# A change to a kernel

A Trainium2 kernel in raw Bass. Each change is traced through the code before it is run; then its result is given, and at the end why.

## The inputs

From the reference program:

~~~python
kernel_name = 'mk_seq_preln_d4_jaxref_r8_9a0b2e'
~~~

The reference program's inputs, by name, type and shape:

~~~text
L0_attn_x: float32 [4, 512, 128]
L0_attn_in_proj_w: float32 [2176, 128]
L0_attn_conv_w: float32 [1024, 1, 4]
L0_attn_conv_b: float32 [1024]
L0_attn_A_param: float32 [16, 64, 64]
L0_attn_ln_w: float32 [1024]
L0_attn_ln_b: float32 [1024]
L0_attn_out_proj_w: float32 [128, 1024]
L0_ffn_W_r: float32 [128, 128]
L0_ffn_W_k: float32 [128, 128]
L0_ffn_W_v: float32 [128, 128]
L0_ffn_mu_r: float32 [128]
L0_ffn_mu_k: float32 [128]
L1_attn_ln_g: float32 [128]
L1_attn_ln_b: float32 [128]
L1_attn_W_in: float32 [128, 512]
L1_attn_conv_w: float32 [256, 1, 4]
L1_attn_conv_b: float32 [256]
L1_attn_W_xproj: float32 [256, 40]
L1_attn_W_dt: float32 [8, 256]
L1_attn_b_dt: float32 [256]
L1_attn_A_log: float32 [256, 16]
L1_attn_D: float32 [256]
L1_attn_W_out: float32 [256, 128]
L1_ffn_Wr: float32 [8, 128]
L1_ffn_W1: float32 [8, 128, 512]
L1_ffn_b1: float32 [8, 512]
L1_ffn_W2: float32 [8, 512, 128]
L1_ffn_b2: float32 [8, 128]
L2_attn_qkv_w: float32 [384, 128]
L2_attn_proj_w: float32 [128, 128]
L2_attn_alpha_log: float32 [16]
L2_attn_beta_log: float32 [16]
L2_ffn_w1_w: float32 [512, 128]
L2_ffn_w1_s: float32 [512]
L2_ffn_w2_w: float32 [512, 128]
L2_ffn_w2_s: float32 [512]
L2_ffn_h1_w: float32 [512, 512]
L2_ffn_h1_s: float32 [512]
L2_ffn_h2_w: float32 [512, 512]
L2_ffn_h2_s: float32 [512]
L2_ffn_w3_w: float32 [128, 512]
L2_ffn_w3_s: float32 [128]
L3_attn_W_in: float32 [128, 512]
L3_attn_W_A: float32 [256, 16]
L3_attn_W_B: float32 [256, 16]
L3_attn_W_C: float32 [256, 16]
L3_attn_W_out: float32 [256, 128]
L3_attn_norm_w: float32 [256]
L3_ffn_Wg: float32 [128, 8]
L3_ffn_w_gate: float32 [8, 128, 512]
L3_ffn_b_gate: float32 [8, 512]
L3_ffn_w_up: float32 [8, 128, 512]
L3_ffn_b_up: float32 [8, 512]
L3_ffn_w_down: float32 [8, 512, 128]
L3_ffn_b_down: float32 [8, 128]
~~~

## The kernel

This version passes the check below. Parts that the changes do not touch are left out, as marked.

~~~python
from contextlib import ExitStack
import concourse.bass as bass
from concourse import mybir
F32 = mybir.dt.float32
F32R = mybir.dt.float32r
BF16 = mybir.dt.bfloat16
U32 = mybir.dt.uint32
I32 = mybir.dt.int32
ALU = mybir.AluOpType
ACT = mybir.ActivationFunctionType
AX = mybir.AxisListType
P = 128
T = 512
NC = T // P
NS = 2
NB = 4
ROUNDS = NB // NS
PAD = 3
NE = 8
PAIR = 2
NBLK = PAIR * 2 * T // P + NE - 1
NGRP = (NBLK + 3) // 4
# ... lines 23 to 47 left out
POFF = {}
_n = 0
for _k, _w in PCOLS:
    POFF[_k] = (_n, _w)
    _n += _w
PTOT = _n
CCOLS = [("ident", P), ("tri", T), ("iota8", NE), ("token", PAIR * NC), ("second", NC), ("spare", NBLK), ("blocks", NBLK + 1), ("limits", PAIR * NC), ("pick", 32),
         ("pos", T), ("m_ref", REF + 64), ("mod128", P), ("mod64", P)]
COFF = {}
_n = 0
for _k, _w in CCOLS:
    COFF[_k] = (_n, _w)
    _n += _w
CTOT = _n
OFF_RECT = [0, 0, P, 3 * P]
OFF_D0 = 6 * P
OFF_D1 = OFF_D0 + T
NKEY = OFF_D1 + T
OFF_MT = [0, 512, 896, 1152]
NMT = 1280
# ... lines 68 to 78 stand in the diff
def members(m, i):
    return 1 if (m, i % NS) == (0, 0) else PAIR
def blocks_of(m, i):
    return members(m, i) * 2 * T // P + NE - 1
def groups_of(m, i):
    return (blocks_of(m, i) + 3) // 4
def visits(m, i, own=True):
# ... lines 86 to 133 stand in the diff
    def __init__(self, sems, base, total, before):
        self.sems, self.base, self.total, self.before = sems, base, total, before
    def __getitem__(self, i):
        return self.sems[i % NS]
    def at(self, i, k):
        return self.before(i) + self.base + (self.total[i % NS] if k == -1 else k + 1)
# ... lines 140 to 149 stand in the diff
    for k in turns("sp"):
        if met[k] < len(labels[k]):
            label = labels[k][met[k]]
            if label and label[2][0] == "w":
                order.append((label[0], label[1], int(label[2][1:])))
        met[k] += 1
    return order
def network(nc, x_d, w_d, p_d, c_d, sel_d, a_d, e1_d, e3_d, r8_d, xs_d, ys_d, out_d, layers=NLAYERS):
    ctx = ExitStack()
    def sb(name, shape, dt=F32):
        return ctx.enter_context(nc.sbuf_tensor(name, shape, dt))
    def sem(name):
        return ctx.enter_context(nc.semaphore(name))
    with ctx:
        W = sb("weights", [P, WTOT])
        PR = sb("params", [P, PTOT])
        CN = sb("consts", [P, COFF["pos"][0]])
# ... lines 167 to 172 left out
        XT = [sb(f"xT{s}", [P, PAD + T]) for s in range(NS)] * ROUNDS
        BIG1 = [sb(f"big1_{s}", [P, 8, T]) for s in range(NS)] * ROUNDS
        big2 = [sb(f"big2_{s}", [P, 16 * ROW]) for s in range(NS)] * ROUNDS
        BIG2 = [b[:, 0:4 * T].rearrange("p (k n) -> p k n", k=4) for b in big2]
        MT = [sb(f"mt{s}", [P, NMT]) for s in range(NS)] * ROUNDS
        KEY = [sb(f"key{s}", [P, NKEY]) for s in range(NS)] * ROUNDS
        XN = [KEY[s][:, 0:T].rearrange("p (c n) -> p c n", c=NC) for s in range(NB)]
        PARTS = sb("qkv_parts", [P, 2, 3, T], F32R)
        QSPL = [sb(f"q128_{s}", [96, T]) for s in range(NS)] * ROUNDS
        Q128 = [q[0:N0, :] for q in QSPL]
        BT = [sb(f"bT{s}", [N0, T]) for s in range(NS)] * ROUNDS
        UP = [sb(f"up{s}", [P, 2, PAD + T]) for s in range(NS)] * ROUNDS
        cv = [sb(f"cv{s}", [P, 2 * NC * ROW]) for s in range(NS)] * ROUNDS
# ... lines 186 to 188 left out
        XR = [[cv[s][:, h * NC * ROW:(h + 1) * NC * ROW].rearrange("p (c n) -> p c n", c=NC) for h in range(PAIR)]
# ... lines 190 to 200 left out
        nhalf = sb("nhalf", [P, PAIR * NC])
        ones = sb("ones", [P, 1])
        sc = sb("setup_cols", [P, 17])
        stat = [sb(f"stat{s}", [P, PAIR * NC * 6]) for s in range(NS)] * ROUNDS
        mv = [sb(f"mv{s}", [P, PAIR * NC, 2]) for s in range(NS)] * ROUNDS
        ve = [sb(f"ve{s}", [P, PAIR * NC]) for s in range(NS)] * ROUNDS
        rstd = [sb(f"rstd{s}", [P, PAIR * NC]) for s in range(NS)] * ROUNDS
# ... lines 208 to 210 left out
        negr = [sb(f"negr{s}", [N3, 8]) for s in range(NS)] * ROUNDS
# ... lines 212 to 215 left out
        YS = [MT[s][:, 0:2 * T].rearrange("p (g n) -> p g n", g=2) for s in range(NB)]
        SG = [KEY[s][:, 0:2 * T].rearrange("p (g n) -> p g n", g=2) for s in range(NB)]
        YG = [[UP[s][:, :, PAD:PAD + T], YS[s]] for s in range(NB)]
        def small(s, at, n, rows=P):
            return KEY[s][0:rows, 2 * T + at:2 * T + at + n]
        def early(s, at, n, rows=P):
            return KEY[s][0:rows, at:at + n]
        class Routing:
            def __init__(self, m, s):
                self.n = c2 = members(m, s) * NC
                self.blocks = nb = blocks_of(m, s)
# ... lines 227 to 230 left out
                self.posu = small(s, 272, 2 * c2).bitcast(U32)
# ... lines 232 to 238 left out
        routing = [[Routing(m, s) for s in range(NS)] * ROUNDS for m in range(2)]
# ... lines 240 to 242 left out
        whof = [early(s, 272, 24, 1) for s in range(NB)]
        trib = sb("tri_bf16", [P, P], BF16)
        oneb = sb("one_bf16", [P, 1], BF16)
        in_sem = {n: sem(f"in_{n}") for n in ("p", "c", "pos", "tables", "selr", "sel", "r8", "a")}
        wsem = [sem(f"in_w{i}") for i in range(4)]
        setup_dve = sem("setup_dve")
        setup_act = sem("setup_act")
        setup_pe = sem("setup_pe")
        known = sem("known")
        go = {e: sem(f"go_{e}") for e in ("pe", "act", "dve", "pool")}
        general_ended = sem("general_ended")
        stored = sem("stored")
        x_in = [sem(f"x_in{i}") for i in range(NB)]
        ring_in = [sem(f"ring_in{i}") for i in range(RING)]
        expert_out = [sem(f"expert_out_stream{s}") for s in range(NS)]
        first_rows = [[sem(f"first_rows{s}_{h}") for h in range(PAIR)] for s in range(NS)] * ROUNDS
        pool_own = sem("pool_own")
        scattered = [sem(f"scattered{s}") for s in range(NS)] * ROUNDS
        gathered = [[[sem(f"gathered{s}_{h}_{r}") for r in range(2)] for h in range(PAIR)] for s in range(NS)] * ROUNDS
        xg_in = [[sem(f"xg_in{s}_{g}") for g in range(NGRP)] for s in range(NS)] * ROUNDS
        ys_out = [[sem(f"ys_out{s}_{g}") for g in range(2)] for s in range(NS)] * ROUNDS
        setup_pool = sem("setup_pool")
        setup_fill = sem("setup_fill")
        zeroed = sem("scratch_zeroed")
        FILLED = 16 * sum(len(tables) for tables in xs_d)
        dve_own = sem("dve_own")
        act_own = sem("act_own")
        g_dma, g_row, g_ps, g_sum = (sem(f"g_{n}") for n in ("dma", "row", "ps", "sum"))
        stage_sems = {(e, n, s): sem(f"{e}_stage{n}_stream{s}")
                      for e, m in (("pe", 9), ("act", 7), ("dve", 9), ("pool", 4)) for n in range(m) for s in range(NS)}
        raised = {}
        now = [-1]
        nth = {}
        in_general = [False]
        def layer_begins():
            now[0] += 1
            nth.clear()
        def S(engine, *total):
            total = total * NS if len(total) == 1 else total
            n = nth.get(engine, 0)
            nth[engine] = n + 1
            layer = now[0]
            raised[engine, n, layer] = total
            def before(i):
                if in_general[0]:
                    return 0
                play = PLAYS[i % NS]
                return sum(raised.get((engine, n, l), (0,) * NS)[i % NS] for l, _ in play[:play.index((layer, i // NS))])
            return Signal([stage_sems[engine, n, s] for s in range(NS)], 0, total, before)
# ... lines 292 to 353 left out
        class Moe:
            def __init__(self, gated):
                layer_begins()
                m = int(gated)
                each = [members(m, s) for s in range(NS)]
                groups = [groups_of(m, s) for s in range(NS)]
                blocks = [blocks_of(m, s) for s in range(NS)]
                self.n = Norm(samples=each)
                x_done.append(S("dve", *each))
                self.lg = S("pe", *each)
                self.rk = S("pe", 1)
                self.tr = S("pe", *groups)
                self.up = S("pe", *[n * (1 + m) for n in blocks])
                self.dn = S("pe", *blocks)
                self.ex = S("act", 1)
                self.gt = S("act", *groups)
                self.act = S("act", *blocks)
                self.sh = S("dve", 1)
# ... lines 372 to 378 stand in the diff
        layer_begins()
        n4 = Norm()
        x_done.append(S("dve", 1))
        a_p = S("pe", 3)
        a_r = S("pe", 3 * NB0)
        a_red = S("pe", NB0)
        a_y = S("pe", 1)
        a_ks = S("act", NB0)
        a_hi = S("act", 3)
        a_f = S("dve", 3)
        a_lo = S("dve", 3)
        a_kv = S("dve", NB0)
        a_cum = S("dve", NB0)
        a_qk = S("dve", NB0)
        a_o = S("dve", 1)
        layer_begins()
        n5 = Norm()
# ... lines 396 to 429 left out
        def pr(name, j=0, n=1):
            o, _ = POFF[name]
# ... lines 432 to 444 left out
        def whole(programs, s):
            for layer, r in PLAYS[s]:
                if layer in programs:
                    yield from programs[layer](r * NS + s)
# ... lines 449 to 455 left out
        def first_block_general(eng, name, program, own=None):
            eng.wait_ge(zeroed, FILLED)
            in_general[0] = True
            for r in range(ROUNDS):
                if own:
                    own[0] = 0
                for s in STREAMS:
                    for _ in program(r * NS + s):
                        pass
                if name != "pool":
# ... lines 466 to 468 left out
                    continue
# ... lines 470 to 477 left out
            if own:
                own[0] = 0
        @block.sync
        def _(sp):
            sp.dma_start(BIG1[1][:, 0, :], a_d).then_inc(in_sem["a"], 16)
            sp.dma_start(PR[:], p_d).then_inc(in_sem["p"], 16)
            kept, staged = COFF["pos"][0], COFF["m_ref"][0]
            sp.dma_start(CN[:], c_d[:, 0:kept]).then_inc(in_sem["c"], 16)
            for i in STREAMS:
                sp.dma_start(X[i][:], x_d[i]).then_inc(x_in[i], 16)
            sp.dma_start(SETUP[0:N0, 0:CTOT - staged], c_d[0:N0, staged:CTOT]).then_inc(in_sem["tables"], 16)
            sp.dma_start(W[:, cuts[0]:cuts[1]], w_d[:, cuts[0]:cuts[1]]).then_inc(wsem[0], 16)
            sp.wait_ge(wsem[0], 16)
            sp.dma_start(rden[:], c_d[:, kept:staged]).then_inc(in_sem["pos"], 16)
            sp.dma_start(R8[:], r8_d).then_inc(in_sem["r8"], 16)
            sp.dma_start(STAGE, sel_d[:, 0:2 * NB0 * P]).then_inc(in_sem["selr"], 16)
            for i in range(NS, NB):
                sp.dma_start(X[i][:], x_d[i]).then_inc(x_in[i], 16)
            sp.wait_ge(setup_fill, 1)
            for k in STREAMS:
                for table in xs_d[k]:
                    flat = table.rearrange("(p b) n -> p (b n)", p=P)
                    sp.dma_start(flat, FILL[:, 0:table.shape[0] // P * ROW]).then_inc(zeroed, 16)
            sp.wait_ge(zeroed, FILLED)
            loads = expert_loads()
            def moe_loads(m):
# ... lines 504 to 509 stand in the diff
                        if label[0] == "w":
                            q = loads.index((m, s, n))
                            if n == 0:
                                sp.wait_ge(g.eb[s], g.eb.at(s, 0))
                            if q >= RING:
                                pm, pi, pb = loads[q - RING]
                                sp.wait_ge(moe[pm].y[pi], moe[pm].y.at(pi, pb))
                            e = sp.value_load(whoi[s][0:1, n:n + 1], min_val=0, max_val=NE - 1)
                            src = (e3_d if m else e1_d)[bass.ds(e, 1)].rearrange("o p n -> p (o n)")
# ... lines 519 to 534 stand in the diff
                        for r in range(2):
                            lo = (PAIR * r + h) * T
                            sp.dma_start(YG[s][h][:, r, :].rearrange("p (c n) -> p c n", c=NC),
                                         ys_d[s % NS][lo:lo + T].rearrange("(c p) n -> p c n", p=P))\
                                .then_inc(gathered[s][h][r], 16)
                    for r in range(PAIR * m):
                        yield
                        sp.wait_ge(x_done[layers - 1][s], x_done[layers - 1].at(s, r))
                        sp.dma_start(out_d[r * NS + s], X[r * NS + s][:]).then_inc(stored, 16)
                return layer
            walk("sp", {3: moe_loads(0), 7: moe_loads(1)})
            sp.wait_ge(stored, 16 * NB)
        @block.gpsimd
        def _(pool):
            own = [0]
            def power(s, after, done, samples=1):
                yield
                pool.wait_ge(after[s], after.at(s, 0))
                n = samples * NC
                pool.tensor_tensor(rstd[s][:, 0:n], ve[s][:, 0:n], nhalf[:, 0:n], ALU.pow).then_inc(done[s], 1)
            def ln(n, s, samples=1):
                yield from power(s, n.var, n.rs, samples)
            def state_space(general):
                def layer(s):
                    yield from ln(n0, s)
                    if general:
# ... lines 561 to 575 left out
                return layer
            def mamba(s):
                yield from ln(n2o, s)
                yield from ln(n2, s)
                for n in range(NM):
                    yield
                    pool.wait_ge(m_bs[s], m_bs.at(s, n))
                    if n == 0:
                        pool.wait_ge(m_mix[s], m_mix.at(s, 2))
                    else:
                        pool.wait_ge(m_scan[s], m_scan.at(s, 4 * n - 2))
                    pool.tensor_tensor(BIG2[s][:, 1, :], BIG1[s][:, 3, :], MT[s][:, 0:T], ALU.mult).then_inc(m_d1[s], 1)
            def plain(layer):
                return lambda s: ln(norms[layer], s)
            def experts(m):
                def layer(s):
                    g = moe[m]
# ... lines 593 to 607 stand in the diff
                                    pool.tensor_tensor(marks, marks, cn("second"), ALU.add).then_inc(pool_own, 1)
                                    pool.wait_ge(pool_own, own[0])
# ... lines 610 to 616 stand in the diff
                            pool.wait_ge(g.y[s], g.y.at(s, b if last else b + 3))
                        half, cols = b // 4 % 2, slice(b % 4 * P, (b % 4 + 1) * P)
                        pool.indirect_dma_start(ys_d[s % NS], bass.IndirectOffsetOnAxis(ap=goal[s][:, b:b + 1], axis=0),
                                                YS[s][:, half, cols], None).then_inc(ys_out[s][half], 16)
                return layer
            def last_scan(s):
                yield from ln(n6, s)
                yield from power(s, s_var, s_rs)
            pool.memset(FILL, 0.0).then_inc(setup_pool, 1)
            pool.wait_ge(known, 3)
            alike = pool.value_load(flag[0:1, 0:1], min_val=0, max_val=1)
            with pool.If(alike == 0):
                first_block_general(pool, "pool", state_space(True))
            walk("pool", dict(enumerate([state_space(False), plain(1), mamba, experts(0), plain(4), plain(5), last_scan,
                                         experts(1)])))
        @block.scalar
        def _(act):
            own = [0]
            def step(ins):
                own[0] += 1
                ins.then_inc(act_own, 1)
                act.wait_ge(act_own, own[0])
            def setup():
                act.wait_ge(in_sem["p"], 16)
                act.activation(sc[0:N0, 0:1], pr("a0")[0:N0], ACT.Exp).then_inc(setup_act, 1)
# ... lines 642 to 667 left out
            def state_space(general):
# ... lines 669 to 704 left out
                def layer(s):
# ... lines 706 to 728 left out
                return layer
# ... lines 730 to 784 left out
            def slots_turned(g, s, k):
                blocks = min(4, blocks_of(moe.index(g), s) - 4 * k)
# ... lines 787 to 790 left out
                act.activation(XGT[s][:, k % 4, 0:blocks * P], bank(s, 2 + k % 2)[:, 0:blocks * P], ACT.Copy)\
                    .then_inc(g.gt[s], 1)
            loads = expert_loads()
            def experts(m):
                def layer(s):
                    g = moe[m]
                    yield from turned(g.n, s)
                    if members(m, s) == PAIR:
# ... lines 799 to 802 left out
                    for b in range(blocks_of(m, s)):
                        for k in GROUPS_AT.get(b, ()):
                            if k < groups_of(m, s):
# ... lines 806 to 813 left out
                        for k in range(4):
                            cols = slice(k * P, (k + 1) * P)
                            if m:
                                last = act.activation(SG[s][:, b % 2, cols], bank(s, 0)[:, cols], ACT.Silu,
                                                      bias=bias[:, k:k + 1])
                            else:
                                last = act.activation(HID[s][:, b % 4, cols], bank(s, b % 2)[:, cols], ACT.Gelu,
                                                      bias=bias[:, k:k + 1])
                        last.then_inc(g.act[s], 1)
                return layer
# ... lines 824 to 895 left out
            with act.If(alike == 0):
                first_block_general(act, "act", state_space(True), own)
            decay_tables()
            walk("act", dict(enumerate([state_space(False), feed_forward, mamba, experts(0), attention, ternary,
                                        last_scan, experts(1)])))
        @block.vector
        def _(dve):
            own = [0]
            def step(ins):
                own[0] += 1
                ins.then_inc(dve_own, 1)
                dve.wait_ge(dve_own, own[0])
# ... lines 908 to 969 left out
            def norm(n, s, *pairs):
                for h, (src, dst) in enumerate(pairs):
# ... lines 972 to 977 left out
                for h, (src, dst) in enumerate(pairs):
                    for c in range(NC):
                        j = h * NC + c
                        last = dve.tensor_scalar(dst[:, c, :], src[:, c, :], mv[s][:, j, 0:1],
                                                 rstd[s][:, j:j + 1], ALU.subtract, ALU.mult)
                    last.then_inc(n.done[s], 1)
            def after_previous(layer, s):
                at = PLAYS[s % NS].index((layer, s // NS))
                if at and not in_general[0]:
                    before, r = PLAYS[s % NS][at - 1]
                    dve.wait_ge(x_done[before][s], x_done[before].at(r * NS + s % NS, -1))
            def layer_norm(layer, s):
                yield
                if not layer:
                    dve.wait_ge(x_in[s], 16)
                after_previous(layer, s)
                yield from norm(norms[layer], s, (X[s], XH[s]))
            def pair_norm(layer, s):
                yield
                after_previous(layer, s)
# ... lines 998 to 1004 stand in the diff
                step(dve.tensor_scalar(v[:, j, :], u[:, j, PAD:PAD + T], pr(*wcol(3)), pr(*bcol), ALU.mult, ALU.add))
                step(dve.scalar_tensor_tensor(v[:, j, :], u[:, j, 2:2 + T], pr(*wcol(2)), v[:, j, :], ALU.mult, ALU.add))
                step(dve.scalar_tensor_tensor(v[:, j, :], u[:, j, 1:1 + T], pr(*wcol(1)), v[:, j, :], ALU.mult, ALU.add))
                return dve.scalar_tensor_tensor(v[:, j, :], u[:, j, 0:T], pr(*wcol(0)), v[:, j, :], ALU.mult, ALU.add)
            def masked_scores(s, ready_, done):
                for k in range(4):
                    n = T - k * P
                    yield
                    dve.wait_ge(ready_[s], ready_.at(s, k))
                    dve.tensor_tensor(MT[s][:, OFF_MT[k]:OFF_MT[k] + n], bank(s, k)[:, k * P:T], cn("tri")[:, 0:n],
                                      ALU.mult).then_inc(done[s], 1)
            def add_x(s, src, done=None):
                ins = dve.tensor_tensor(X[s][:, :, :], X[s][:, :, :], src, ALU.add)
                if done is None:
                    step(ins)
                else:
                    ins.then_inc(done[s], 1)
            def state_space(general):
# ... lines 1023 to 1035 left out
                def scan_general(s):
# ... lines 1037 to 1039 left out
                    for j in range(NB0):
# ... lines 1041 to 1052 left out
                        with dve.Fori(0, N0) as n:
                            dve.tensor_scalar(rows[0:N0, 0:T], BT[s][:, :], ident[0:N0, bass.ds(n, 1)], None, ALU.mult)
                            dve.tensor_scalar(rows[0:N0, T:2 * T], Q128[s][:, :], ident[0:N0, bass.ds(n, 1)], None, ALU.mult)
# ... lines 1056 to 1059 left out
                            dve.tensor_tensor_scan(h[:, 1, :], decay[:, bass.ds(n + j * N0, 1)].broadcast_to([P, T]),
# ... lines 1061 to 1075 left out
                def layer(s):
# ... lines 1077 to 1119 left out
                return layer
# ... lines 1121 to 1194 left out
            def route(m, s):
                g, v = moe[m], routing[m][s]
                c2, nb = v.n, v.blocks
                for h in range(members(m, s)):
# ... lines 1199 to 1224 left out
                dve.tensor_tensor(v.past, ends[0:1].unsqueeze(1).broadcast_to([1, nb, NE]),
                                  cn("blocks", 1)[:, 0:nb].unsqueeze(2).broadcast_to([1, nb, NE]), ALU.is_le)
                step(dve.tensor_tensor(first, ends, used, ALU.subtract))
                dve.tensor_reduce(whof[s][:, 0:nb], v.past, AX.X, ALU.add)
                step(dve.tensor_scalar(first, first, float(P), -1.0, ALU.mult, ALU.add))
                dve.tensor_scalar(whoi[s][:, 0:nb], whof[s][:, 0:nb], NE - 1.0, None, ALU.min).then_inc(g.eb[s], 1)
                step(dve.tensor_tensor(v.place[:, 0], ranks, first.unsqueeze(1).broadcast_to([P, c2, NE]), ALU.add))
                dve.tensor_tensor(v.place[:, 1], v.place[:, 0], v.oneh[:, 1], ALU.mult)
                step(dve.tensor_tensor(v.place[:, 0], v.place[:, 0], v.oneh[:, 0], ALU.mult))
                step(dve.tensor_reduce(v.posf, v.place.rearrange("p r c e -> p (r c) e"), AX.X, ALU.add))
                dve.tensor_copy(v.posu, v.posf).then_inc(g.pos[s], 1)
                yield
                dve.wait_ge(g.ex[s], g.ex.at(s, 0))
                step(dve.tensor_reduce(v.mass[:, 0, :], v.shifted[:, :, 0:2] if m else v.shifted, AX.X, ALU.add))
                step(dve.reciprocal(v.mass[:, 1, :], v.mass[:, 0, :]))
                step(dve.tensor_tensor(v.top[:, :, 0:2], v.shifted[:, :, 0:2],
                                       v.mass[:, 1, :].unsqueeze(2).broadcast_to([P, c2, 2]), ALU.mult))
            loads = expert_loads()
# ... lines 1243 to 1251 stand in the diff
                yield
# ... lines 1253 to 1259 stand in the diff
            def gated_sum(m, s):
                for h in range(members(m, s)):
# ... lines 1262 to 1268 stand in the diff
                        if r == 0:
                            step(last)
                        else:
                            last.then_inc(x_done[7 if m else 3][s], 1)
            def experts_gelu(s):
                yield from pair_norm(3, s)
                yield from route(0, s)
                for b in range(blocks_of(0, s)):
                    yield from result(0, s, b)
                yield from gated_sum(0, s)
            def experts_silu(s):
                g = moe[1]
                yield from pair_norm(7, s)
                yield from route(1, s)
                for b in range(NBLK):
                    bias = ring[:, loads.index((1, s, b)) % RING, 1540:1544]
                    yield
# ... lines 1286 to 1289 left out
                    for k in range(4):
                        cols = slice(k * P, (k + 1) * P)
                        last = dve.scalar_tensor_tensor(HID[s][:, b % 4, cols], bank(s, 1)[:, cols], bias[:, k:k + 1],
                                                        SG[s][:, b % 2, cols], ALU.add, ALU.mult)
# ... lines 1294 to 1389 left out
            with dve.If(alike == 0):
                first_block_general(dve, "dve", state_space(True), own)
            walk("dve", dict(enumerate([state_space(False), feed_forward, mamba, experts_gelu, attention, ternary,
                                        last_scan, experts_silu])))
        @block.tensor
        def _(pe):
# ... lines 1396 to 1403 left out
            def by_token(s, k, lhs, rhs, blocks):
                for c in range(NC):
                    for b in range(blocks):
                        last = pe.matmul(bank4(s, k)[:, c, :], lhs(b, c), rhs(b), start=(b == 0), stop=(b == blocks - 1))
# ... lines 1408 to 1420 left out
            def state_space(general):
# ... lines 1422 to 1490 left out
                def layer(s):
# ... lines 1492 to 1524 left out
                return layer
# ... lines 1526 to 1605 left out
            def turn_slots(g, s, k):
                m = moe.index(g)
                yield
                pe.wait_ge(xg_in[s][k], 16 * sum(groups_of(*v) > k for v in visits(m, s)))
# ... lines 1610 to 1615 left out
                for b in range(min(4, blocks_of(m, s) - 4 * k)):
                    last = pe.transpose(bank4(s, 2 + k % 2)[:, b, :], XG[s][:, k % 4, b * ROW:b * ROW + P], ident)
                last.then_inc(g.tr[s], 1)
            def down(m, s, b):
# ... lines 1620 to 1626 left out
                group = {0: 2, 1: 3, 4: 4, 9: 5}.get(b, NGRP)
                if group < groups_of(m, s):
                    pe.wait_ge(g.gt[s], g.gt.at(s, group))
# ... lines 1630 to 1633 left out
            def experts(m, name):
                def layer(s):
                    g = moe[m]
                    for h in range(members(m, s)):
# ... lines 1638 to 1642 left out
                    for b in range(blocks_of(m, s)):
                        for k in GROUPS_AT.get(b, ()):
                            if k < groups_of(m, s):
# ... lines 1646 to 1664 left out
                    yield from down(m, s, blocks_of(m, s) - 1)
                return layer
            def attention(s):
# ... lines 1668 to 1678 left out
                for b in range(NB0):
                    for k, (src, m, free) in enumerate(((1, b, a_ks), (2, NB0 + b, a_kv), (0, b, a_qk))):
# ... lines 1681 to 1696 left out
            def ternary(s):
                yield from turn(n5, s)
                for j in range(4):
                    for r, name in enumerate(("t_w1", "t_w2")):
# ... lines 1701 to 1774 left out
            walk("pe", dict(enumerate([state_space(False), feed_forward, mamba, experts(0, "r1"), attention, ternary,
                                       last_scan, experts(1, "r3")])))
def layout(i):
    import numpy as np
    f = {k: np.asarray(v) for k, v in i.items()}
    blocks = lambda a: np.concatenate([a[k * P:(k + 1) * P] for k in range(a.shape[0] // P)], 1)
    cols = lambda v: np.ascontiguousarray(v.reshape(-1, P).T)
    wx = f["L1_attn_W_xproj"]
    bc = wx[:, 8:40]
    t4 = lambda a: blocks(a.T)
    gap = np.zeros((2 * P, 16), np.float32)
    hk = {
        "l0_in": f["L0_attn_in_proj_w"].T,
        "l0_out": blocks(f["L0_attn_out_proj_w"].T),
        "f0_r": f["L0_ffn_W_r"].T, "f0_k": f["L0_ffn_W_k"].T, "f0_v": f["L0_ffn_W_v"].T,
        "m_in": f["L1_attn_W_in"],
        "m_x": blocks(np.concatenate([bc, bc, bc, wx[:, 0:8]], 1)), "m_out": blocks(f["L1_attn_W_out"]),
# ... lines 1792 to 1794 left out
        "s_abc": blocks(np.concatenate([x for k in "ABC" for x in (f["L3_attn_W_" + k], gap)], 1)),
        "s_out": blocks(f["L3_attn_W_out"]), "r3": f["L3_ffn_Wg"],
    }
    wts = np.concatenate([hk[k] for k, _ in WCOLS], 1)
    tap = lambda a: a[:, 0, :].reshape(-1, P, 4).transpose(1, 0, 2).reshape(P, -1)
    a0 = f["L0_attn_A_param"][0, 0]
    pk = {
        "conv0_w": tap(f["L0_attn_conv_w"]), "conv0_b": cols(f["L0_attn_conv_b"]), "lnw": cols(f["L0_attn_ln_w"]),
        "lnb": cols(f["L0_attn_ln_b"]), "mu_r": cols(f["L0_ffn_mu_r"]), "mu_k": cols(f["L0_ffn_mu_k"]),
        "g1": cols(f["L1_attn_ln_g"]), "b1g": cols(f["L1_attn_ln_b"]), "conv1_w": tap(f["L1_attn_conv_w"]),
        "conv1_b": cols(f["L1_attn_conv_b"]), "b_dt": cols(f["L1_attn_b_dt"]),
        "alog": f["L1_attn_A_log"].reshape(2, P, NM).transpose(1, 0, 2).reshape(P, 32), "dm": cols(f["L1_attn_D"]),
        "w1_s": cols(f["L2_ffn_w1_s"]), "w2_s": cols(f["L2_ffn_w2_s"]),
        "h1_s": cols(f["L2_ffn_h1_s"]), "h2_s": cols(f["L2_ffn_h2_s"]), "normw": cols(f["L3_attn_norm_w"]),
# ... lines 1809 to 1812 left out
    prm = np.concatenate([pk[k] for k, _ in PCOLS], 1)
    row = lambda v: np.broadcast_to(np.asarray(v, np.float32), (P, len(v)))
    t = np.arange(T)
    ck = {
# ... lines 1817 to 1819 left out
        "iota8": row(np.arange(NE)), "token": np.arange(P)[:, None] + P * np.arange(PAIR * NC)[None, :],
        "second": row([PAIR * T] * NC), "spare": PAIR * 2 * T + np.arange(P * NBLK).reshape(P, NBLK), "blocks": row(np.arange(NBLK + 1)), "limits": row(np.arange(PAIR * NC) * P),
        "pick": (np.arange(P)[:, None] % 32 == np.arange(32)[None, :]).astype(np.float32),
    }
    cst = np.concatenate([np.asarray(ck[k], np.float32) for k, _ in CCOLS], 1)
# ... lines 1825 to 1830 left out
    w1, w2 = f["L1_ffn_W1"], f["L1_ffn_W2"]
# ... lines 1832 to 1834 left out
    x4 = lambda a: a.reshape(4, NC, P, P)
    return {
        "x": x4(f["L0_attn_x"]).transpose(0, 2, 1, 3), "w": wts, "p": prm, "c": cst, "sel": sel,
        "a": f["L0_attn_A_param"].reshape(NB0, P, N0).transpose(1, 0, 2).reshape(P, NB0 * N0),
        "e1": np.concatenate([w1, fold(w2), percol(f["L1_ffn_b1"]), perrow(f["L1_ffn_b2"])], 2),
# ... lines 1840 to 1843 left out
def build(nc, arrays, layers=NLAYERS):
# ... lines 1845 to 1847 left out
    xs = [[nc.dram_tensor(f"slots{s}_{m}_{i}_dram", (blocks_of(m, i) * P, ROW), F32, kind="Internal").ap()
           for m, i in visits(1, s)] for s in range(NS)]
    ys = [nc.dram_tensor(f"results{s}_dram", (PAIR * 2 * T + NBLK * P, P), F32, kind="Internal").ap() for s in range(NS)]
    network(nc, d["x"], d["w"], d["p"], d["c"], d["sel"], d["a"], d["e1"], d["e3"], d["r8"], xs, ys,
            out.rearrange("b (c p) n -> b p c n", c=NC), layers)
def kernel(**inputs):
# ... lines 1854 to 1860 left out
    return r.results[0]["out_0_dram"]
~~~

## The check

Each version is built for the chip and then run in the instruction-level simulator with its race detector on. The run must end, and the outputs must be finite and agree with the reference within bounds. A version can fail by a data race, a semaphore race, a deadlock, NaN or inf, wrong values, a read of memory that it has not written, or a refusal by the build. The simulator fills memory that was never written with NaN and refuses most reads of bytes that still belong to an earlier tile.

## Change 1, to the kernel above

~~~diff
--- before.py
+++ after.py
@@ -68,11 +68,13 @@
 RING = 4
 ROW = P + 1
 EW = (1024 + 4 + P, 1536 + 8 + P)
-SP_MOE = ["w0", "w1", "x0", "x1", "x2", "x3", "w2", "w3", "x4", "w4", "w5", "w6", "x5", "w7", "w8", "w9",
-          "w10", "w11", "w12", "w13", "w14", "w15", "w16", "w17", "w18", "w19", "w20", "w21", "w22"]
+SP_MOE = ["w0", "w1", "x0", "x1", "x2", "x3", "w2", "w3", "x4", "w4", "w5", "w6", "x5", "w7", "y0", "w8", "w9", "w10",
+          "w11", "y1", "w12", "w13", "w14", "w15", "y2", "w16", "w17", "w18", "w19", "y3", "w20", "w21", "w22", "y4", "y5"]
+SP_LAST = ["w0", "w1", "x0", "x1", "x2", "x3", "w2", "w3", "x4", "w4", "w5", "w6", "x5", "w7", "w8", "w9",
+           "w10", "w11", "w12", "w13", "w14", "w15", "w16", "w17", "w18", "w19", "w20", "w21", "w22"]
 GROUPS_AT = {1: (2, 3), 5: (4,), 10: (5,)}
-SP_ALONE = ["w0", "w1", "x0", "x1", "x2", "x3", "w2", "w3", "w4", "w5", "w6", "w7", "w8", "w9", "w10", "w11",
-            "w12", "w13", "w14"]
+SP_ALONE = ["w0", "w1", "x0", "x1", "x2", "x3", "w2", "w3", "w4", "w5", "w6", "w7", "y0", "w8", "w9", "w10", "w11", "y1",
+            "w12", "w13", "w14", "y2", "y3"]
 FRONT, BACK = (0, 1, 2), (4, 5, 6)
 PLAYS = [[(k, r) for r in range(ROUNDS) for k in (*FRONT, 3, *BACK)] + [(7, 0)],
          [(k, r) for r in range(ROUNDS) for k in FRONT] + [(3, 0)] + [(k, r) for r in range(ROUNDS) for k in BACK] + [(7, 0)]]
@@ -86,48 +88,52 @@
     play = PLAYS[i % NS]
     upto = play.index((7 if m else 3, i // NS)) + own
     return [(int(k == 7), r * NS + i % NS) for k, r in play[:upto] if k in (3, 7)]
+def sends(m, i):
+    return m * (i % NS)
 def stores(m, i, half, own=True):
-    return sum(sum(b // 4 % 2 == half for b in range(blocks_of(*v))) for v in visits(m, i, own))
+    return sum(sum(b // 4 % 2 == half and (sends(*v) or b % 4 == 0) for b in range(blocks_of(*v))) for v in visits(m, i, own))
+def returns(m, i, h):
+    return sum((16 if sends(*v) else 64) * (members(*v) > h) for v in visits(m, i))
 RUNS = {
     "pe": [
         1, 1, 1, 1, 1, 1, 12, 5, 2, 3, 2, 3, 1, 1, 3, 2, 1, 2, 2, 2, 2, 5, 3, 2, 2, 5, 27, 1, 3, 1, 4, 1, 4,
         6, 2, 10, 1, 11, 1, 10, 1, 1, 3, 5, 5, 1, 4, 1, 1, 1, 4, 2, 4, 2, 4, 3, 8, 4, 8, 4, 8, 4, 8, 4, 8,
-        4, 6, 4, 2, 4, 2, 4, 1, 15, 2, 1, 4, 3, 5, 4, 3, 1, 3, 2, 6, 1, 6, 1, 5, 14, 2, 6, 4, 1, 1, 4, 4, 2,
-        4, 2, 4, 1, 1, 2, 5, 1, 1, 1, 1, 17, 1, 11, 1, 10, 2, 1, 3, 1, 1, 4, 10, 1, 2, 1, 3, 1, 4, 1, 1, 1,
-        10, 4, 3, 1, 7, 4, 4, 4, 1, 8, 2, 4, 2, 3, 1, 4, 1, 1, 1, 3, 1, 5, 2, 3, 8, 4, 4, 5, 2, 3, 2, 1, 2,
-        3, 1, 1, 4, 3, 4, 1, 3, 5, 46, 5, 1, 1, 1, 3, 1, 2, 2, 4, 9, 3, 4, 2, 4, 3, 4, 3, 4, 2, 4, 4, 4, 3,
-        4, 2, 4, 3, 4, 3, 4, 2, 4, 3, 4, 3, 4, 1, 4, 1, 1, 1, 1, 5, 1, 26, 2, 1, 1, 1, 8, 3, 3, 2, 4, 1, 5,
-        1, 3, 2, 2, 1, 3, 4, 1, 1, 1, 3, 1, 21, 1, 2, 1, 3, 5, 1, 7, 1, 2, 1, 5, 2, 5, 1, 7, 1, 1, 1, 1, 1,
-        6, 1, 1, 1, 3, 3, 34, 2, 1, 7, 1, 2, 1, 5, 2, 5, 1, 7, 1, 1, 1, 1, 1, 9, 1, 1, 2, 2, 1, 3, 1, 30, 4,
-        1, 2, 1, 3, 2, 3, 1, 8, 1, 1, 1, 2, 1, 7, 1, 1, 2, 1, 1, 2, 1, 41, 75],
+        4, 6, 4, 2, 4, 1, 1, 1, 3, 1, 12, 2, 4, 3, 4, 2, 4, 3, 2, 3, 1, 4, 1, 4, 1, 1, 1, 2, 8, 1, 4, 6, 2,
+        3, 9, 2, 4, 4, 1, 1, 2, 6, 1, 1, 1, 1, 17, 1, 11, 1, 10, 2, 1, 8, 1, 1, 1, 3, 2, 2, 1, 7, 1, 2, 1,
+        3, 2, 2, 1, 8, 4, 3, 1, 5, 4, 3, 4, 3, 3, 1, 1, 5, 3, 2, 1, 2, 4, 1, 8, 2, 4, 2, 3, 1, 4, 1, 1, 1,
+        3, 1, 5, 2, 3, 8, 4, 4, 3, 4, 1, 2, 1, 5, 3, 2, 1, 2, 1, 33, 1, 10, 2, 1, 5, 1, 2, 1, 1, 2, 1, 1, 8,
+        1, 1, 1, 3, 1, 2, 1, 1, 1, 5, 9, 3, 4, 2, 4, 3, 4, 3, 4, 2, 4, 3, 4, 3, 4, 1, 27, 2, 1, 5, 1, 2, 1,
+        3, 1, 20, 1, 1, 5, 1, 5, 1, 6, 1, 2, 2, 3, 2, 4, 1, 1, 1, 3, 2, 3, 1, 1, 25, 1, 1, 1, 4, 5, 1, 26,
+        2, 1, 1, 1, 1, 7, 1, 1, 1, 2, 2, 5, 1, 11, 1, 2, 1, 2, 1, 6, 1, 1, 1, 7, 2, 1, 7, 1, 2, 1, 6, 2, 7,
+        1, 7, 1, 1, 1, 1, 1, 9, 1, 1, 2, 2, 1, 3, 1, 30, 7, 1, 2, 1, 3, 2, 5, 1, 9, 1, 3, 1, 5, 1, 8, 1, 2,
+        1, 1, 1, 2, 1, 6, 1, 22, 75],
     "act": [
         1, 1, 1, 1, 1, 1, 9, 3, 2, 2, 1, 1, 2, 2, 3, 1, 4, 2, 1, 3, 1, 1, 1, 3, 3, 3, 2, 3, 3, 1, 2, 9, 7,
-        2, 1, 4, 1, 2, 2, 3, 10, 1, 2, 1, 1, 1, 1, 3, 2, 1, 1, 1, 2, 2, 3, 2, 1, 1, 2, 2, 3, 1, 3, 2, 3, 1,
-        3, 2, 3, 1, 3, 2, 3, 1, 3, 2, 3, 1, 3, 2, 3, 7, 2, 12, 2, 3, 6, 3, 2, 1, 1, 2, 8, 11, 1, 2, 2, 3, 1,
-        4, 1, 2, 1, 5, 1, 2, 1, 3, 1, 4, 2, 8, 1, 3, 5, 6, 1, 2, 1, 2, 2, 1, 1, 5, 2, 3, 1, 8, 1, 1, 4, 3,
-        4, 6, 2, 5, 1, 1, 9, 3, 1, 3, 2, 1, 1, 2, 3, 1, 3, 2, 3, 2, 1, 1, 12, 3, 11, 3, 1, 3, 5, 2, 10, 3,
-        3, 1, 1, 1, 5, 2, 3, 2, 1, 1, 5, 2, 3, 1, 1, 1, 5, 2, 3, 1, 1, 1, 5, 2, 3, 1, 3, 1, 1, 4, 1, 7, 8,
-        2, 2, 1, 4, 1, 2, 1, 3, 6, 1, 1, 3, 1, 4, 5, 2, 2, 1, 2, 1, 2, 3, 1, 1, 3, 1, 1, 8, 3, 5, 2, 2, 1,
-        2, 1, 2, 5, 3, 8, 3, 1, 2, 4, 1, 2, 1, 1, 1, 1, 3, 2, 3, 2, 1, 1, 14, 29],
+        2, 1, 4, 1, 2, 2, 3, 10, 1, 2, 1, 1, 2, 1, 2, 2, 1, 1, 1, 2, 2, 3, 2, 1, 1, 2, 2, 3, 1, 3, 2, 3, 1,
+        3, 2, 3, 1, 3, 2, 3, 1, 3, 2, 3, 1, 3, 2, 3, 7, 2, 12, 2, 3, 3, 1, 1, 5, 7, 1, 1, 1, 1, 9, 2, 2, 1,
+        1, 1, 12, 1, 2, 2, 3, 1, 1, 1, 2, 1, 2, 2, 8, 3, 1, 1, 2, 3, 1, 1, 5, 1, 10, 4, 6, 1, 1, 1, 2, 1, 3,
+        1, 8, 1, 1, 4, 3, 4, 6, 2, 5, 1, 1, 9, 3, 1, 3, 15, 1, 2, 1, 4, 1, 10, 1, 2, 6, 1, 1, 2, 5, 1, 1, 5,
+        1, 1, 1, 1, 1, 1, 1, 7, 2, 3, 1, 1, 1, 5, 2, 3, 1, 1, 1, 5, 2, 3, 1, 21, 6, 1, 1, 1, 5, 11, 1, 1, 1,
+        2, 1, 2, 1, 2, 1, 1, 5, 1, 1, 3, 1, 8, 1, 4, 5, 1, 4, 4, 2, 2, 4, 2, 3, 5, 2, 2, 2, 2, 1, 2, 5, 3,
+        8, 6, 5, 2, 2, 1, 1, 2, 1, 3, 2, 5, 1, 1, 1, 1, 1, 8, 29],
     "dve": [
         1, 1, 1, 1, 1, 1, 5, 1, 7, 2, 1, 3, 4, 1, 1, 1, 1, 1, 1, 3, 1, 4, 2, 1, 3, 2, 1, 4, 4, 1, 1, 2, 1,
         1, 2, 1, 2, 1, 1, 2, 2, 2, 1, 1, 3, 1, 3, 1, 7, 1, 4, 1, 1, 1, 3, 1, 2, 2, 3, 1, 2, 1, 3, 1, 2, 2,
         3, 1, 2, 1, 3, 1, 2, 2, 3, 1, 2, 1, 3, 1, 2, 2, 3, 1, 2, 1, 3, 1, 2, 2, 3, 1, 2, 1, 3, 1, 2, 2, 3,
-        1, 2, 1, 3, 1, 1, 3, 1, 2, 1, 2, 1, 1, 1, 4, 1, 1, 2, 19, 1, 7, 3, 4, 2, 1, 1, 2, 1, 2, 1, 1, 3, 1,
-        4, 2, 2, 1, 1, 1, 4, 5, 2, 1, 2, 1, 2, 1, 2, 3, 2, 1, 1, 2, 2, 1, 3, 1, 4, 5, 2, 1, 4, 1, 3, 2, 1,
-        1, 1, 1, 2, 1, 1, 3, 1, 1, 2, 1, 1, 24, 1, 2, 1, 2, 1, 6, 2, 2, 1, 2, 1, 2, 1, 3, 2, 1, 2, 6, 2, 1,
-        1, 2, 1, 3, 1, 7, 2, 1, 2, 1, 1, 4, 1, 4, 1, 1, 1, 4, 2, 1, 1, 2, 1, 3, 2, 1, 1, 1, 1, 2, 1, 1, 4,
-        2, 1, 2, 9, 1, 4, 3, 1, 2, 13, 1, 3, 1, 2, 1, 5, 1, 3, 1, 2, 1, 5, 1, 3, 1, 2, 1, 3, 1, 2, 1, 3, 1,
-        3, 1, 4, 1, 3, 1, 2, 1, 3, 1, 3, 1, 4, 1, 3, 1, 2, 1, 3, 1, 2, 1, 5, 4, 1, 1, 1, 1, 1, 6, 1, 4, 1,
-        1, 1, 15, 1, 8, 5, 1, 2, 1, 5, 1, 1, 1, 20, 2, 2, 1, 5, 2, 3, 1, 2, 1, 4, 1, 2, 2, 1, 2, 3, 1, 1, 3,
-        2, 6, 2, 5, 2, 2, 1, 5, 2, 3, 1, 2, 1, 4, 1, 2, 1, 1, 3, 3, 1, 1, 2, 2, 1, 2, 4, 3, 1, 2, 2, 1, 1,
-        1, 4, 1, 2, 4, 3, 2, 1, 1, 2, 1, 3, 2, 3, 2, 30, 4, 4, 52],
+        1, 2, 1, 3, 1, 1, 3, 1, 2, 1, 2, 1, 1, 1, 4, 1, 1, 2, 27, 1, 5, 1, 3, 1, 1, 1, 1, 2, 2, 1, 1, 1, 1,
+        2, 5, 2, 1, 3, 5, 2, 1, 1, 1, 1, 1, 2, 1, 4, 1, 4, 1, 1, 4, 2, 1, 4, 1, 3, 2, 2, 1, 4, 1, 2, 1, 2,
+        1, 1, 1, 2, 1, 1, 2, 2, 2, 2, 37, 1, 2, 1, 2, 1, 6, 2, 2, 1, 2, 1, 2, 1, 3, 2, 1, 2, 6, 2, 1, 1, 2,
+        1, 3, 1, 7, 2, 1, 2, 1, 1, 4, 1, 1, 1, 1, 1, 2, 4, 1, 2, 1, 1, 1, 1, 2, 10, 1, 1, 2, 2, 1, 1, 1, 2,
+        1, 1, 1, 2, 2, 1, 3, 13, 1, 3, 1, 3, 1, 4, 1, 5, 1, 3, 1, 3, 1, 4, 1, 5, 1, 3, 1, 2, 1, 15, 1, 5, 1,
+        5, 1, 5, 1, 3, 1, 1, 1, 1, 6, 2, 2, 1, 4, 1, 2, 2, 17, 3, 2, 1, 1, 4, 1, 2, 1, 2, 1, 2, 1, 39, 3, 3,
+        2, 1, 19, 1, 1, 1, 2, 1, 4, 2, 4, 1, 2, 1, 6, 1, 2, 1, 1, 3, 3, 1, 1, 2, 2, 1, 2, 4, 3, 3, 2, 2, 1,
+        2, 1, 4, 1, 2, 4, 6, 3, 2, 1, 4, 1, 2, 1, 4, 1, 2, 1, 13, 5, 1, 3, 1, 2, 1, 3, 1, 37],
     "pool": [
-        1, 1, 1, 1, 1, 1, 1, 1, 1, 1, 2, 2, 4, 1, 2, 1, 2, 1, 2, 1, 2, 1, 2, 1, 2, 2, 1, 2, 4, 1, 4, 4, 1,
-        1, 3, 1, 2, 1, 1, 2, 1, 7, 1, 4, 1, 1, 1, 1, 1, 6, 1, 11, 1, 5, 2, 1, 5, 1, 3, 1, 3, 1, 3, 1, 1, 2,
-        1, 2, 9, 1, 7, 1, 1, 2, 1, 1, 18, 1, 1, 2, 1, 8, 1, 5, 1, 3, 4, 8],
+        1, 1, 1, 1, 1, 1, 1, 1, 1, 1, 2, 2, 4, 1, 2, 1, 2, 1, 2, 1, 2, 1, 2, 1, 2, 2, 1, 2, 8, 8, 9, 3, 1,
+        9, 1, 4, 1, 1, 1, 1, 1, 17, 1, 2, 14, 3, 1, 3, 1, 4, 1, 4, 1, 2, 1, 1, 9, 1, 10, 3, 1, 1, 18, 19,
+        16, 16],
     "sp": [
-        1, 1, 20, 31, 49, 8, 2, 2, 2, 23],
+        1, 1, 23, 35, 57, 7, 1, 6, 1, 4, 1, 20],
 }
 NLAYERS = 8
 class Signal:
@@ -140,10 +146,10 @@
 def turns(who):
     return [i % 2 for i, run in enumerate(RUNS[who]) for _ in range(run)]
 def sp_order(m, i):
-    return SP_MOE if members(m, i) == PAIR else SP_ALONE
+    return SP_LAST if sends(m, i) else SP_MOE if members(m, i) == PAIR else SP_ALONE
 def expert_loads():
     labels = [[None] + [(int(layer == 7), r * NS + k, label) for layer, r in PLAYS[k] if layer in (3, 7)
-                        for label in sp_order(int(layer == 7), k) + ["results"] * members(int(layer == 7), k) + ["out"] * (PAIR * (layer == 7))]
+                        for label in sp_order(int(layer == 7), k) + ["results"] * (members(1, k) * sends(int(layer == 7), k)) + ["out"] * (PAIR * (layer == 7))]
               for k in range(NS)]
     met = [0] * NS
     order = []
@@ -372,7 +378,7 @@
                 self.mk = S("dve", 1)
                 self.eb = S("dve", 1)
                 self.pos = S("dve", 1)
-                self.to = S("dve", *groups)
+                self.to = S("dve", *[n * sends(m, s) for s, n in enumerate(groups)])
                 self.h = S("dve", *[n * m for n in blocks])
                 self.y = Signal(expert_out, 0, blocks, lambda i: sum(blocks_of(*v) for v in visits(m, i, False)))
         moe.append(Moe(False))
@@ -504,6 +510,7 @@
                 def layer(s):
                     g = moe[m]
                     xs = xs_d[s % NS][len(visits(m, s)) - 1].rearrange("(b p) n -> p b n", p=P)
+                    ys = ys_d[s % NS][0:blocks_of(m, s) * P].rearrange("(b p) n -> p b n", p=P)
                     for label in sp_order(m, s):
                         n = int(label[1:])
                         yield
@@ -519,16 +526,23 @@
                             sp.dma_start(ring[:, q % RING, 0:EW[m]], src).then_inc(ring_in[q % RING], 16)
                             continue
                         blocks = min(4, blocks_of(m, s) - 4 * n)
+                        if label[0] == "y":
+                            sp.wait_ge(g.y[s], g.y.at(s, 4 * n + blocks - 1))
+                            sp.dma_start(ys[:, 4 * n:4 * n + blocks],
+                                         YS[s][:, n % 2, 0:blocks * P].rearrange("p (b n) -> p b n", b=blocks))\
+                                .then_inc(ys_out[s][n % 2], 16)
+                            continue
                         if n == 0:
                             for h in range(members(m, s)):
                                 sp.wait_ge(first_rows[s][h], 64 * sum(members(*v) > h for v in visits(m, s)))
                             sp.wait_ge(scattered[s], 64 * sum(members(*v) for v in visits(m, s)))
                         elif n >= 4:
                             sp.wait_ge(g.tr[s], g.tr.at(s, n - 4))
-                            sp.wait_ge(g.to[s], g.to.at(s, n - 4))
+                            if sends(m, s):
+                                sp.wait_ge(g.to[s], g.to.at(s, n - 4))
                         sp.dma_start(XG[s][:, n % 4, 0:blocks * ROW].rearrange("p (b n) -> p b n", b=blocks),
                                      xs[:, 4 * n:4 * n + blocks]).then_inc(xg_in[s][n], 16)
-                    for h in range(members(m, s)):
+                    for h in range(members(m, s) * sends(m, s)):
                         yield
                         for half in range(2):
                             sp.wait_ge(ys_out[s][half], 16 * stores(m, s, half))
@@ -593,15 +607,14 @@
                     yield from ln(g.n, s, members(m, s))
                     v, n = routing[m][s], members(m, s)
                     table = xs_d[s % NS][len(visits(m, s)) - 1]
-                    for r in range(2):
-                        for h in range(n):
+                    for r, h in [(r, h) for r in range(2) for h in range(n)] if sends(m, s) else [(r, h) for h in range(n) for r in range(2)]:
                             for c in range(NC):
                                 j = r * v.n + h * NC + c
                                 yield
                                 if r == h == c == 0:
                                     pool.wait_ge(g.pos[s], g.pos.at(s, 0))
                                     pool.wait_ge(zeroed, FILLED)
-                                if r and c == 0:
+                                if sends(m, s) and r and c == 0:
                                     pool.wait_ge(first_rows[s][h], 64 * sum(members(*q) > h for q in visits(m, s)))
                                     marks = XR[s][h][:, :, P]
                                     own[0] += 1
@@ -610,7 +623,19 @@
                                 pool.indirect_dma_start(table, bass.IndirectOffsetOnAxis(ap=v.posu[:, j:j + 1], axis=0),
                                                         XR[s][h][:, c, :], None)\
                                     .then_inc(scattered[s] if r else first_rows[s][h], 16)
-                    for b in range(v.blocks):
+                    for h in range(n * (1 - sends(m, s))):
+                        for r in range(2):
+                            for c in range(NC):
+                                j = r * v.n + h * NC + c
+                                yield
+                                if h == r == c == 0:
+                                    for half in range(2):
+                                        pool.wait_ge(ys_out[s][half], 16 * stores(m, s, half))
+                                pool.indirect_dma_start(YG[s][h][:, r, c * P:(c + 1) * P], None,
+                                                        ys_d[s % NS][0:v.blocks * P],
+                                                        bass.IndirectOffsetOnAxis(ap=v.posu[:, j:j + 1], axis=0))\
+                                    .then_inc(gathered[s][h][r], 16)
+                    for b in range(v.blocks * sends(m, s)):
                         last = b // 4 == (v.blocks - 1) // 4
                         if last or b % 4 == 0:
                             yield
@@ -998,7 +1023,7 @@
                 m = layer // 4
                 both = [(X[(s + h * NS) % NB], XR[s][h][:, :, 0:P]) for h in range(members(m, s))]
                 yield from norm(norms[layer], s, *both)
-                for h in range(members(m, s)):
+                for h in range(members(m, s) * sends(m, s)):
                     step(dve.tensor_copy(XR[s][h][:, :, P], cn("token")[:, h * NC:(h + 1) * NC]))
             def conv(s, j, wcol, bcol):
                 u, v = UP[s], CV[s]
@@ -1243,9 +1268,8 @@
             def result(m, s, b):
                 g = moe[m]
                 slot = loads.index((m, s, b)) % RING
-                if b % 4 == 0:
+                if sends(m, s) and b % 4 == 0:
                     k, n = b // 4, min(4, blocks_of(m, s) - b)
-                    yield
                     dve.wait_ge(xg_in[s][k], 16 * sum(groups_of(*v) > k for v in visits(m, s)))
                     marks = XG[s][:, k % 4, 0:n * ROW].rearrange("p (b n) -> p b n", n=ROW)[:, :, P]
                     dve.tensor_copy(goal[s][:, b:b + n], marks).then_inc(g.to[s], 1)
@@ -1253,7 +1277,7 @@
                 dve.wait_ge(g.dn[s], g.dn.at(s, b))
                 group, cols = b // 4, slice(b % 4 * P, (b % 4 + 1) * P)
                 if b % 4 == 0 and group >= 2:
-                    dve.wait_ge(ys_out[s][group % 2], 16 * (stores(m, s, group % 2, False) + 4 * (group // 2)))
+                    dve.wait_ge(ys_out[s][group % 2], 16 * (stores(m, s, group % 2, False) + (4 if sends(m, s) else 1) * (group // 2)))
                 dve.tensor_tensor(YS[s][:, group % 2, cols], bank4(s, 2 + b % 2)[:, 0, :], ring[:, slot, EW[m] - P:EW[m]],
                                   ALU.add)\
                     .then_inc(g.y[s], 1)
@@ -1262,7 +1286,7 @@
                     x = X[h * NS + s]
                     for r in range(2):
                         yield
-                        dve.wait_ge(gathered[s][h][r], 16 * sum(members(*v) > h for v in visits(m, s)))
+                        dve.wait_ge(gathered[s][h][r], returns(m, s, h))
                         for c in range(NC):
                             last = dve.scalar_tensor_tensor(x[:, c, :], YG[s][h][:, r, c * P:(c + 1) * P],
                                                             routing[m][s].top[:, h * NC + c, r:r + 1], x[:, c, :], ALU.mult, ALU.add)
~~~

### Trace

1. The diff, in order.
 - `SP_MOE`, `SP_ALONE`: labels `y0`..`y5` (`y0`..`y3`) added. `SP_LAST` is the old list.
 - `sends(m, i) = m * (i % NS)`: 1 only for layer 7 of stream 1. `stores` and the new `returns` give totals for `ys_out` and `gathered`.
 - `RUNS` for all five engines.
 - `sp_order`, `expert_loads`: list choice, and "results" only where `sends`.
 - `self.to`: totals times `sends`.
 - SP: view `ys`, a `y` branch (YS to `ys_d`, `ys_out`), the `g.to` wait and the result loads made conditional.
 - Pool: scatter order, new indirect gathers from `ys_d` into `YG` (`gathered`), old scatter loop only where `sends`.
 - DVE: token column of XR and marks copy only where `sends`; a `yield` removed; the `ys_out` and `gathered` thresholds.

2. Lists and counts. Members 1 gives 8+7 = 15 blocks, 4 groups; members 2 gives 23 blocks, 6 groups. `SP_MOE` has 23 w + 6 x + 6 y = 35 labels, `SP_ALONE` 15+4+4 = 23, `SP_LAST` 29. Group 5 holds 3 blocks, and so does group 3 of the 15-block case, as `min(4, ...)` yields.

3. Do the `RUNS` totals fit? SP stream 0: 1+23+57+1+1+1 = 84, against 1+23+23+35+2 outs = 84. Stream 1: 1+35+7+6+4+20 = 73, against 1+35+29+2 results+2 outs = 69. Four turns are surplus. Pool stream 1 likewise: the list sums to 119, and layer 7 with `sends` has 8 sending steps where a gathering layer would have 16, so 8 are surplus. The list fits a version in which both streams gather. `walk` is left out. However, a generator of 68 yields ends on its 69th call, so the old exact total (65 for 64 yields) already ran past the last yield; exhaustion must be tolerated. `expert_loads` itself guards with `met[k] < len(labels[k])`, so its ring order still follows the issue order.

4. Does the SP order stall with the shifted tail? The tail is: stream 0 through `y4`; stream 1 `w0 w1 x0..x3 w2`; stream 0 `y5`; stream 1 `w3 x4 w4 w5 w6 x5`; out; `w7..w10`; out; the rest. Stream 1's `w0` waits for stream 0's result 19, `w2` for 21, and `y5` for 22. `w4` waits for stream 1's result 0, `w10` for result 6. Each needs only loads already issued. The two outs have at least as many loads before them as in the fitted order (`w10` instead of `w9`). No cycle appears on SP.

5. Within a non-sending layer: `y0` waits result 3 and follows `w7`, which in a single-stream stretch waits result 3 too. DVE at b = 8 waits `16 * (before + 1)`, that is `y0`; b = 12 waits `y1`; b = 16 waits two of half 0 (`y0`, `y2`); b = 20 waits `y1`, `y3`. `y2` comes after `w15`, before block 16 loads. Only one store per half is in flight, so each count names one store. This closes.

6. Pool order. The ending runs are 18, 19, 16, 16: stream 1's 16 scatters fall in the 19, then stream 0's 16 gathers, then stream 1's sends. Could stream 0's gathers wait on stream 1? They wait on `ys_out` full, that is `y5`, which SP issues before stream 1's `w3`. DVE at stream 1's b = 8 waits for pool sends that follow those gathers, but block 8 is loaded after `y5` was issued. No cycle.

7. The removed `yield` puts the marks copy earlier in stream 1's DVE program. Can it wait for something later? For k = 0 to 3 the loads `x0`..`x3` come right after `w1`. `x4` waits `tr(0)` and `to(0)`, `x5` `tr(1)` and `to(1)`; marks for groups 4 and 5 come at b = 16 and 20. The caller in `experts_silu` is left out, but none of these thresholds needs a later marks copy. This holds.

8. `gathered` counts. A non-sending visit has four gathers per (h, r), each `.then_inc(gathered[s][h][r], 16)`: 64. Stream 0 for h = 0: 64, 128, then 192; h = 1: 64 at layer 7. Stream 1: 64, then 64+16 = 80. `returns` gives the same numbers. The wait asks for all that can have been raised, so intermediate sums do not matter, which is what the Trainium skill's DMA page asks.

9. `ys_out` on stream 1: 3 stores per half at layer 3 from SP, then 12 and 11 sends from Pool. `stores` returns 3 before, 15 and 14 after. Pool waits for the 3s before gathering and DVE waits for the gathers, so the two issuers never overlap.

10. Memory order. `YG[s][1]` is `YS[s]`, so a gather for h = 1 overwrites what `y` stores read; Pool first waits both halves in full. `ys_d` is read only after that wait, and the next writer of `ys_d` waits `g.y`, which DVE raises only after consuming `gathered`. `YG[s][0]` lies in UP, whose earlier users precede `g.y`. Ordered.

11. Does the gather address the right rows? `ys` is `"(b p) n -> p b n"`, so block b, slot p goes to row 128b + p. The table loaded into XG is viewed the same way, and `posu` scattered tokens to those rows. Stored rows 0 to 128*blocks-1 cover every `posu`, and `ys_d` has 4992 rows. Operands are `[P, 128]` SBUF, a DRAM table and `[P, 1]` offsets, issued on Pool, which the Trainium skill's DMA page assigns to indirect transfers.

12. Is `posu` still alive at the gathers? It lies at KEY columns 1296 to 1311; `SG` and `XN` stay below 1024. `mass` and `top` are written while scatters may still read `posu`, so an overlap there would already have been a race. The remaining Routing offsets are left out. The next layer's KEY writers come after `gathered`.

13. Without `g.to`, what protects XG? `x4` overwrites slot 0 after `tr(0)`; only the PE transpose reads XG in a non-sending layer, and DVE's read is gone with it.

14. XR's column P is no longer written in non-sending layers, yet scatters move `XR[s][h][:, c, :]`, 129 wide. The columns sit in `cv` at 128, 257, ... up to 1031 for h = 1, c = 3. A convolution view of 2*T columns would cover all but 1031, which stream 1 scatters at layer 3; the view's lines are left out, so the contents may be NaN. Who consumes them? The transpose takes `b * ROW:b * ROW + P`, without column P, and the marks copy is skipped. Stream 1's layer 7 writes tokens before its scatter and has its own table. No value depends on it; what remains is whether a bare move of such bytes is refused.

15. Weighing: semaphores, rows and slots agree. The riskiest new access is Pool's gather into `YS[s]`, closed by the `ys_out` wait on both halves. The unwritten token column is the leading doubt, then the surplus turns. The forecast is a pass.

Verdict before the run: it passes the check (chance of passing: 70 in 100).

### Result

The version read memory that it had not written, or went out of bounds.

~~~text
RuntimeError: Attempt to read data for sbuf tensor cv1 (id: 35) accessed memory that's partially uninitialized
~~~

## Trying a fix

Step 14 found this: `cv1` is stream 1's `cv`, whose column 1031 is the token column of `XR[1][1][:, 3, :]`. `pair_norm` skips it at layer 3, where `sends(0, 1)` is 0, yet the 129-wide scatter reads it. The factor `sends(m, s)` is the fault; stream 0's layer 7 has it too.

~~~diff
--- before.py
+++ after.py
@@ -1024,5 +1024,5 @@
                 both = [(X[(s + h * NS) % NB], XR[s][h][:, :, 0:P]) for h in range(members(m, s))]
                 yield from norm(norms[layer], s, *both)
-                for h in range(members(m, s) * sends(m, s)):
+                for h in range(members(m, s)):
                     step(dve.tensor_copy(XR[s][h][:, :, P], cn("token")[:, h * NC:(h + 1) * NC]))
             def conv(s, j, wcol, bcol):
~~~

Every row that Pool scatters is again complete: the copy is a waited `step` before `route` raises `g.pos`, for which the scatters wait. It adds no `yield`, so the turns stay, and nothing reads the marks in gathering layers. The gathers, the `y` stores and the surplus turns never ran to the end, so a second fault there may have been hidden. Their counts and order recount correctly, which favours a pass. Chance of passing: 83 in 100.

The patched version stopped with an error in the simulator.

~~~text
RuntimeError: Attempt to update semaphore #161 ys_out1_0 in software dma but it must start at 0 and instead its value is 48
~~~

### A second try, on top of the first

The first fault is gone: the run gets past the `cv1` read to one that it hid. The message's 48 is three `y` stores of 16 on half 0 of stream 1 at layer 3: `y0` and `y2` of one 23-block visit store groups 0 and 2, and `y4` stores group 4. SP raises `ys_out1_0` with them. At layer 7 Pool's scatter raises it from a software DMA, which must start at 0. The change's SP `y` branch set this off. `gathered` of stream 1 is mixed the other way, Pool's 64 before SP's 16. The Trainium skill's DMA page asks for a dedicated semaphore, at 0 at first DMA use. The sending layer therefore needs its own semaphores for both, with totals that leave out the gathering visits; renaming one alone leaves the mixture.

~~~diff
--- before.py
+++ after.py
@@ -92,7 +92,8 @@
     return m * (i % NS)
 def stores(m, i, half, own=True):
-    return sum(sum(b // 4 % 2 == half and (sends(*v) or b % 4 == 0) for b in range(blocks_of(*v))) for v in visits(m, i, own))
+    return sum(sum(b // 4 % 2 == half and (sends(*v) or b % 4 == 0) for b in range(blocks_of(*v)))
+               for v in visits(m, i, own) if sends(*v) == sends(m, i))
 def returns(m, i, h):
-    return sum((16 if sends(*v) else 64) * (members(*v) > h) for v in visits(m, i))
+    return sum((16 if sends(*v) else 64) * (members(*v) > h) for v in visits(m, i) if sends(*v) == sends(m, i))
 RUNS = {
     "pe": [
@@ -268,4 +269,6 @@
         xg_in = [[sem(f"xg_in{s}_{g}") for g in range(NGRP)] for s in range(NS)] * ROUNDS
         ys_out = [[sem(f"ys_out{s}_{g}") for g in range(2)] for s in range(NS)] * ROUNDS
+        sent_out = [sem(f"sent_out{g}") for g in range(2)]
+        sent_in = [[sem(f"sent_in{h}_{r}") for r in range(2)] for h in range(PAIR)]
         setup_pool = sem("setup_pool")
         setup_fill = sem("setup_fill")
@@ -546,10 +549,10 @@
                         yield
                         for half in range(2):
-                            sp.wait_ge(ys_out[s][half], 16 * stores(m, s, half))
+                            sp.wait_ge(sent_out[half], 16 * stores(m, s, half))
                         for r in range(2):
                             lo = (PAIR * r + h) * T
                             sp.dma_start(YG[s][h][:, r, :].rearrange("p (c n) -> p c n", c=NC),
                                          ys_d[s % NS][lo:lo + T].rearrange("(c p) n -> p c n", p=P))\
-                                .then_inc(gathered[s][h][r], 16)
+                                .then_inc(sent_in[h][r], 16)
                     for r in range(PAIR * m):
                         yield
@@ -643,5 +646,5 @@
                         half, cols = b // 4 % 2, slice(b % 4 * P, (b % 4 + 1) * P)
                         pool.indirect_dma_start(ys_d[s % NS], bass.IndirectOffsetOnAxis(ap=goal[s][:, b:b + 1], axis=0),
-                                                YS[s][:, half, cols], None).then_inc(ys_out[s][half], 16)
+                                                YS[s][:, half, cols], None).then_inc(sent_out[half], 16)
                 return layer
             def last_scan(s):
@@ -1278,5 +1281,6 @@
                 group, cols = b // 4, slice(b % 4 * P, (b % 4 + 1) * P)
                 if b % 4 == 0 and group >= 2:
-                    dve.wait_ge(ys_out[s][group % 2], 16 * (stores(m, s, group % 2, False) + (4 if sends(m, s) else 1) * (group // 2)))
+                    dve.wait_ge((sent_out if sends(m, s) else ys_out[s])[group % 2],
+                                16 * (stores(m, s, group % 2, False) + (4 if sends(m, s) else 1) * (group // 2)))
                 dve.tensor_tensor(YS[s][:, group % 2, cols], bank4(s, 2 + b % 2)[:, 0, :], ring[:, slot, EW[m] - P:EW[m]],
                                   ALU.add)\
@@ -1287,5 +1291,5 @@
                     for r in range(2):
                         yield
-                        dve.wait_ge(gathered[s][h][r], returns(m, s, h))
+                        dve.wait_ge((sent_in if sends(m, s) else gathered[s])[h][r], returns(m, s, h))
                         for c in range(NC):
                             last = dve.scalar_tensor_tensor(x[:, c, :], YG[s][h][:, r, c * P:(c + 1) * P],
~~~

Each DMA semaphore now has one issuer and starts at 0. In the sending layer `sent_out` ends at 12 and 11 stores of 16, `sent_in` at 16 each; the gathering totals stay as they were. Six more semaphores are needed, which should fit. The layer 3 stores were waited for by Pool before its gathers, so no order is lost. The surplus turns and the tail of the run remain untested, but the counts close, which favours a pass. Chance of passing: 80 in 100.

The patched version passed the check.

The pass confirms the pair: the restored token write and the split semaphores. It cures both faults, though nothing was run on a chip. The `ys_out` split answers the second message. The second try said that `gathered` needed a split as well; the runs do not show that: Pool's software gathers raise it first, from 0, and SP's loads come later, behind the `ys_out1_0` update at which the run stopped. The `sent_in` split was never tested alone, and neither were the new totals. The first message names `cv1` but no column; that column 1031 was the unwritten one rests on the left-out views of `cv`. The patch costs six semaphores and puts back a token copy that the gathering path has no use for. The gathers and `y` stores stay, so the change's purpose is kept.

## Why change 1 failed

Two rules decide. The first is the stated check: reading unwritten memory fails, and a DMA source is a read. Before the change every layer wrote column P ahead of its scatter.

The second is the rule for DMA semaphores quoted in the second try, as the message applies it: a semaphore must be at 0 when a software DMA first raises it. Before the change `ys_out` was raised by Pool's scatters alone and `gathered` by SP's loads alone. The change let both issuers raise stream 1's copies, in different layers. For `ys_out` SP came first, so Pool's software DMA found 48. That the layers never overlap does not help, as the count is carried over. For `gathered` Pool came first and found 0.

On a chip stale bytes would travel to column P of the slot table and XG. The printed transpose takes `b * ROW:b * ROW + P`, and the marks copy runs only under `sends`, so for the token column only the checker objects (chip not run).

The trace in hindsight. Step 14 reached the exact place of the first fault, then argued "No value depends on it; what remains is whether a bare move of such bytes is refused" and left that question open. The check answers it: a version fails by "a read of memory that it has not written", with no exemption for a copy whose result is unused. It also stayed on stream 1; stream 0 would meet the same bare column of its own buffer at layer 7, unless a left-out line writes it.

Step 9 had the second fault in its hands: "3 stores per half at layer 3 from SP, then 12 and 11 sends from Pool". It concluded that "the two issuers never overlap", which is true, and did not ask what value the software DMA finds at its first use. Step 15 then summed up that the semaphores agree. The forecast of the first try repeated this: the counts recounted correctly, but the issuers had not been compared.

The patched version keeps the surplus turns of step 3 and passes, so they do no harm there. The recounted numbers of steps 2, 8, 9 and 11 hold.

To carry over. When a change makes a write conditional, compare the full width of every remaining reader, DMA sources included, with what is still written. Under a checker that refuses unwritten reads, a value nobody uses is no defence. When a change moves a DMA to another issuer, check each semaphore's issuers and its value when a software DMA first raises it, as well as its totals.
